# A change to a kernel

A Trainium2 kernel in raw Bass. Each change is traced through the code before it is run; then its result is given, and at the end why.

## The inputs

From the reference program:

~~~python
kernel_name = 'mk_decoder_preln_d2_seqx_r4_6f22cf'
~~~

The reference program's inputs, by name, type and shape:

~~~text
x: float32 [2, 512, 512]
ctx_2048: float32 [2, 1024, 512]
L0_attn_W_in: float32 [2048, 512]
L0_attn_conv_w: float32 [1024, 1024]
L0_attn_W_x: float32 [160, 1024]
L0_attn_W_dt: float32 [1024, 128]
L0_attn_b_dt: float32 [1024]
L0_attn_D: float32 [1024]
L0_attn_W_out: float32 [512, 1024]
L0_xattn_wq: float32 [512, 512]
L0_xattn_bq: float32 [512]
L0_xattn_wkv: float32 [1024, 512]
L0_xattn_bkv: float32 [1024]
L0_xattn_wp: float32 [512, 512]
L0_xattn_bp: float32 [512]
L0_ffn_sw1: float32 [256, 512]
L0_ffn_swg: float32 [256, 512]
L0_ffn_sw2: float32 [512, 256]
L0_ffn_rw1: float32 [16, 256, 128]
L0_ffn_rwg: float32 [16, 256, 128]
L0_ffn_rw2: float32 [16, 128, 256]
L0_ffn_Wg: float32 [16, 512]
L0_ffn_Wdown: float32 [128, 512]
L0_ffn_Wup: float32 [512, 128]
L0_ffn_biases: float32 [16]
L1_attn_qkv_w: float32 [6144, 512]
L1_attn_out_w: float32 [512, 2048]
L1_attn_gate_w: float32 [2048, 512]
L1_attn_norm_w: float32 [2048]
L1_xattn_Wq: float32 [512, 512]
L1_xattn_Wg: float32 [512, 512]
L1_xattn_bg: float32 [512]
L1_xattn_Wkv: float32 [1024, 512]
L1_xattn_Wo: float32 [512, 512]
L1_ffn_gate_w: float32 [2048, 512]
L1_ffn_up_w: float32 [2048, 512]
L1_ffn_down_w: float32 [512, 2048]
~~~

## The kernel

This version passes the check below. Parts that the changes do not touch are left out, as marked.

~~~python
import numpy as np
import concourse.bass as bass
from concourse import mybir
F32 = mybir.dt.float32
BF16 = mybir.dt.bfloat16
U32 = mybir.dt.uint32
F32R = mybir.dt.float32r
ALU = mybir.AluOpType
ACT = mybir.ActivationFunctionType
AX = mybir.AxisListType
P = 128
TOK, DM = 1024, 512
# ... lines 13 to 153 left out
def norm_and_split(c, tag, high, low):
    aggr_done, rstd_done, normed = c.sem(f"{tag}_aggr_done"), c.sem(f"{tag}_rstd_done"), c.sem(f"{tag}_normed")
    turn_and_split(c, tag, high, low, (aggr_done, rstd_done, normed))
def turn_and_split(c, tag, high, low, norm=None):
    nc = c.nc
    turned, high_done, low_done = c.sem(f"{tag}_turned"), c.sem(f"{tag}_high_done"), c.sem(f"{tag}_low_done")
    def tile_of(part, t):
        return part[:, :, t * P:(t + 1) * P]
    with nc.Block() as block:
# ... lines 163 to 167 left out
        def _(dve):
            if norm:
                layernorm_dve(c, tag, *norm)
            for t in range(TT):
                dve.wait_ge(high_done, t + 1)
                nc.vector.tensor_tensor(tile_of(low, t), c.ps[:, t, :].rearrange("p (k t) -> p k t", k=KD),
                                        tile_of(high, t).bitcast(F32), ALU.subtract).then_inc(low_done, 1)
            dve.wait_ge(low_done, TT)
# ... lines 176 to 216 left out
def mixer(c):
# ... lines 218 to 236 left out
    x_low = [c.at(f"a_x_low{n}", [P, KD, BANK], F32R, kb) for n, kb in enumerate((196, 188))]
# ... lines 238 to 242 left out
    high, low, half_set = c.sem("a_high"), c.sem("a_low"), c.sem("a_half_set")
# ... lines 244 to 285 left out
    B_SPLITS = [(in_k, start.wkT[:], [w[:] for w in start.wk_parts]),
# ... lines 287 to 289 left out
    with nc.Block() as block:
        @block.sync
        def _(sp):
# ... lines 293 to 301 left out
            sp.wait_ge(low, len(SPLITS))
# ... lines 303 to 316 left out
        def _(pe):
# ... lines 318 to 320 left out
            for q in range(FIRST):
                pe.wait_ge(low, 2 * (q + 1))
# ... lines 323 to 327 left out
            for m in range(KD):
                for k in range(KI):
                    if k % KHALF == 0:
                        pe.wait_ge(low, 2 * FIRST + 1 + k // KHALF)
# ... lines 332 to 340 left out
            for j, (n, m) in enumerate(JOBS):
# ... lines 342 to 374 left out
        def _(act):
            for loaded, src, dst in SPLITS:
                act.wait_ge(loaded, 16)
                nc.scalar.activation(dst[0], src, ACT.Copy).then_inc(high, 1)
# ... lines 379 to 395 left out
            for j, (n, m) in enumerate(JOBS):
# ... lines 397 to 412 left out
            for loaded, src, dst in B_SPLITS:
                act.wait_ge(loaded, 16)
                nc.scalar.activation(dst[0], src, ACT.Copy).then_inc(b_high, 1)
# ... lines 416 to 424 left out
        def _(dve):
            for i, (_, src, dst) in enumerate(SPLITS):
                dve.wait_ge(high, i + 1)
                nc.vector.tensor_tensor(dst[1], src, dst[0].bitcast(F32), ALU.subtract).then_inc(low, 1)
# ... lines 429 to 445 left out
            for j, (n, m) in enumerate(JOBS):
# ... lines 447 to 485 left out
                def low_start(i):
                    dve.wait_ge(b_high, i + 1)
                    _, src, dst = B_SPLITS[i]
                    nc.vector.tensor_tensor(dst[1], src, dst[0].bitcast(F32), ALU.subtract).then_inc(b_low, 1)
# ... lines 490 to 504 left out
def int8_rows(c, tag, src, ints, scale, n, start=None):
    nc, dve = c.nc, c.nc.vector
    step = c.sem(f"{tag}_step")
    inv = c.at(f"{tag}_inv", [P, n], F32, 50.5)
    nc.vector.tensor_reduce(scale[:], src[:], AX.X, ALU.max, apply_absolute_value=True).then_inc(step, 1)
    dve.wait_ge(step, 1)
    nc.vector.tensor_scalar(scale[:], scale[:], 1.0 / 127.0, 1e-8, ALU.mult, ALU.max).then_inc(step, 1)
    dve.wait_ge(step, 2)
    nc.vector.reciprocal(inv[:], scale[:]).then_inc(step, 1)
    dve.wait_ge(step, 3)
    for j in range(n):
        nc.vector.tensor_scalar(src[:, j, :], src[:, j, :], inv[:, j:j + 1], ROUND, ALU.mult, ALU.add).then_inc(step, 1)
    for j in range(n):
        dve.wait_ge(step, 4 + j)
        last = nc.vector.tensor_scalar(ints[:, j, :], src[:, j, :], -ROUND, None, ALU.add)
# ... lines 520 to 560 left out
def cross_attention(c):
# ... lines 562 to 581 left out
    kS = [c.at(f"b_kS{i}", [P, 4, KEYS], F32R, kb) for i, kb in enumerate((116, 132))]
    qS = [c.at(f"b_qS{i}", [P, 4, BANK], F32R, kb) for i, kb in enumerate((148, 168))]
# ... lines 584 to 615 left out
    SOURCES = ([(xq, xqF, t) for t in range(TT)] + [(wq_int, wqT, m) for m in range(KD)]
# ... lines 617 to 642 left out
    LEAD, TURN_AT = 6, 12
# ... lines 644 to 648 left out
    for slot in range(2 * NSS + 5):
        g, here = slot // SLOTS, len(JOBS)
        if g + 1 < NG and slot % SLOTS == (TURN_AT if g else 13):
# ... lines 652 to 666 left out
    STEPS_AT = {4 * SLOTS + at: step for at, step in
                [(4 + t, ("maxima", t)) for t in range(4)] + [(8, ("scales", 0))] + [(9 + t, ("rounded", t)) for t in range(4)]
                + [(at, ("residual", t)) for t, at in enumerate((21, 23, 25, 29))]
                + [(at, ("stats", t)) for t, at in enumerate((31, 33, 37, 39))]
# ... lines 671 to 689 left out
    def split_rows(sp, g, h):
        s_, rows = g % 2, slice(h * DH, (h + 1) * DH)
        for place, part in enumerate((0, 0, 1)):
            sp.dma_start(kS[s_][place * DH:(place + 1) * DH, h, :].bitcast(F32),
                         k_parts[rows, part, :].bitcast(F32)).then_inc(in_st[s_][h], 16)
        for place, part in enumerate((0, 1, 0)):
# ... lines 696 to 731 left out
    def split_group(pool, g, part):
# ... lines 733 to 739 left out
        src, parts = ((k, k_parts), (q, q_parts))[part % 2]
        if part < 2:
            nc.gpsimd.tensor_copy(parts[:, 0, :], src).then_inc(split_done, 1)
        else:
            pool.wait_ge(split_done, 2 + 4 * (g - 1) + part - 1)
            nc.gpsimd.tensor_tensor(parts[:, 1, :], src, parts[:, 0, :].bitcast(F32), ALU.subtract).then_inc(split_done, 1)
    QJOBS = 2 * KD
    FIRST_AT = {n: list(range(lo, hi)) for n, lo, hi in ((4, 0, 2), (5, 2, 8), (6, 8, 14), (7, 14, 17))}
    with nc.Block() as block:
# ... lines 749 to 802 left out
        def _(pe):
# ... lines 804 to 821 left out
            def turn(j):
                src, _, m = SOURCES[j]
# ... lines 824 to 831 left out
                for k in range(KD):
                    last = nc.tensor.transpose(turned_bank(j)[:, k, :], src[:, m, k * P:(k + 1) * P], c.identb[:])
# ... lines 834 to 868 left out
            for n in range(4, NC):
                units = [(keys, m) for m in range(KD)] + [(values, i) for i in range(PER)]
                jobs = list(FIRST_AT[n])
                for at, (product, i) in enumerate(units):
# ... lines 873 to 1122 left out
        def _(dve):
# ... lines 1124 to 1196 left out
            for n in range(4, NC):
                jobs = list(FIRST_AT[n])
                units = [(None, m) for m in range(KD)] + [(move_value, i) for i in range(PER)]
                for at, (move, i) in enumerate(units):
# ... lines 1201 to 1214 left out
            def rounded(t):
# ... lines 1216 to 1238 left out
            def step(kind, t):
# ... lines 1240 to 1244 left out
                elif kind == "rounded":
                    dve.wait_ge(v_ready, 16)
                    rounded(t)
# ... lines 1248 to 1290 left out
            for slot, here in enumerate(JOBS_AT):
                for j in here:
                    job(j)
                if slot in STEPS_AT:
                    step(*STEPS_AT[slot])
# ... lines 1296 to 1300 left out
            for t in range(4, TT):
                rounded(t)
# ... lines 1303 to 1320 left out
class ExpertsHead:
    E, LAT, HID, SCALE = 16, 128, 256, 2.5
    KH = HID // P
    def __init__(self, c):
        self.c = c
        E, LAT, HID, KH = self.E, self.LAT, self.HID, self.KH
# ... lines 1327 to 1350 left out
        self.w_row = [c.at(f"c_w_row{i}", [P, TOK], F32, kb) for i, kb in enumerate((52, 56))]
# ... lines 1352 to 1356 left out
        self.logit_done, self.prob_done, self.step = (c.sem(f"c_{n}") for n in ("logit_done", "prob_done", "step"))
# ... lines 1358 to 1376 left out
    def load_up(self, sp, which):
        dst, src, loaded = ((self.r1T, "c_r1T", self.in_r1), (self.rgT, "c_rgT", self.in_rg))[which]
        sp.dma_start(dst[:], self.c.dram[src].rearrange("e p n -> p e n")).then_inc(loaded, 16)
# ... lines 1380 to 1443 left out
    def high_weights(self, act, i):
        loaded, src, dst = self.splits[i]
        act.wait_ge(loaded, 16)
        self.c.nc.scalar.activation(dst[0], src, ACT.Copy).then_inc(self.r_high, 1)
# ... lines 1448 to 1465 left out
    def low_weights(self, dve, i):
        _, src, dst = self.splits[i]
        dve.wait_ge(self.r_high, i + 1)
        self.c.nc.vector.tensor_tensor(dst[1], src, dst[0].bitcast(F32), ALU.subtract).then_inc(self.r_low, 1)
    def route(self, dve):
        nc, E, step = self.c.nc, self.E, self.step
        prob, sel, rest, top, total, w = self.prob, self.sel, self.rest, self.top, self.total, self.w
        done = [0]
        def chained(ins):
            done[0] += 1
            ins.then_inc(step, 1)
            dve.wait_ge(step, done[0])
# ... lines 1478 to 1497 left out
def expert_programs(c, head):
    nc = c.nc
    E, LAT, KH = head.E, head.LAT, head.KH
    r1_parts, rg_parts, r2_parts, xl_parts = head.r1_parts, head.rg_parts, head.r2_parts, head.xl_parts
    relu, sq = head.relu, head.sq
    HR, LATE = 4, 2
    h = [c.at(f"c_h{i}", [P, BANK], F32, kb) for i, kb in enumerate((128, 130, 176, 178))]
# ... lines 1505 to 1577 left out
    def gpsimd(pool):
        for j, (e, n, m) in enumerate(UP):
# ... lines 1580 to 1583 left out
    def vector(dve):
# ... lines 1585 to 1589 left out
        for j, (e, n, m) in enumerate(UP):
# ... lines 1591 to 1608 left out
class GatedTensors:
    def __init__(self, c):
# ... lines 1611 to 1627 left out
        self.g_high = [c.at(f"e_g_high{n}", [P, KD, BANK], F32R, kb) for n, kb in enumerate((157, 181))]
# ... lines 1629 to 1729 left out
def linear_attention(c):
# ... lines 1731 to 1745 left out
    w3_parts = [take(f"w3_{part}", [P, 3, KD, P], F32R, 6) for part in ("high", "low")]
# ... lines 1747 to 1757 left out
    ga_parts = [take(f"ga_{part}", [P, SG, TOK], F32R, 8) for part in ("high", "low")]
# ... lines 1759 to 1762 left out
    FR, FSLOTS = 2, 3
# ... lines 1764 to 1780 left out
    f_step, f_scaled, f_ratio, f_rounded, f_rows = (c.sem(f"d_f_{n}") for n in ("step", "scaled", "ratio", "rounded", "rows"))
# ... lines 1782 to 1788 left out
    step, zeroed = c.sem("d_step"), c.sem("d_zeroed")
# ... lines 1790 to 1803 left out
    def pair_weights(sp, p):
        for i, name in enumerate(("d_wq", "d_wk", "d_wg")):
# ... lines 1806 to 1845 left out
    with nc.Block() as block:
# ... lines 1847 to 2070 left out
        def _(act):
            def pair(p, first=0, last=6):
                j = first_job(p)
                for i in range(first, last):
# ... lines 2075 to 2077 left out
                    src = c.ps[:, (j + i) % 2, :]
# ... lines 2079 to 2085 left out
                    if i < 4:
                        dst = (qF, kF)[part][:, tok]
                        nc.scalar.activation(dst, src, ACT.Silu).then_inc(proj_moved, 1)
                    else:
                        nc.scalar.activation(ga[:, p % 2, tok], src, ACT.Sigmoid).then_inc(proj_moved, 1)
# ... lines 2091 to 2158 left out
            for i, (loaded, count, raw, parts) in enumerate(c_splits):
# ... lines 2160 to 2191 left out
        def _(dve):
            nc.vector.memset(S[:], 0.0).then_inc(step, 1)
            nc.vector.memset(ones[:], 1.0)
            dve.wait_ge(step, 1)
            dve.wait_ge(in_c, 48)
            steps = [1]
            f_steps = [0]
            def weight_scales(u):
                src = fw[:, u % FSLOTS, :]
# ... lines 2201 to 2203 left out
                mx_scales(c, f_step, f_steps, f_scaled, src, fscale[:], finv[:], FR)
                for i in range(FR):
                    rows, factor = mx_parts(src, FR)[i], mx_parts(finv[:], FR)[i]
                    dve.wait_ge(f_scaled, FR * u + i + 1)
                    mx_times(nc.vector, rows, factor).then_inc(f_ratio, 1)
            def weight_round(u):
                src = fw[:, u % FSLOTS, :]
# ... lines 2211 to 2213 left out
                mx_round(c, f_step, f_steps, f_rounded, src, faux[:], FR)
                for i in range(FR):
                    rows, factor = mx_parts(src, FR)[i], mx_parts(fscale[:], FR)[i]
# ... lines 2217 to 2242 left out
            def states(p):
# ... lines 2244 to 2246 left out
                for ch in range(CH - 1):
                    for hh in range(2):
# ... lines 2249 to 2255 left out
                        if hh == 0:
                            last.then_inc(step, 1)
                            steps[0] += 1
                    last.then_inc(s_ready, 1)
                    dve.wait_ge(step, steps[0])
# ... lines 2261 to 2322 left out
            low_values(0)
            for i in range(3):
                low_weights(1, i)
            round_weights(2 * UNITS_FIRST - 2)
            for p in range(PAIRS):
                mask_products(p, 0)
                decay_keys(p)
                if p % SG == 0 and p > 0:
                    low_outputs(p // SG - 1)
                if 1 <= p < PAIRS - 1:
                    for b in range(2):
                        low_gated(p - 1, b)
                mask_products(p, 1)
                if p % SG == 0 and p > 0:
                    add_outputs(p // SG - 1)
                if 1 <= p < PAIRS - 1:
                    round_weights(2 if p in (PAIRS - 4, PAIRS - 3) else 1)
                low_weights(p + 2, 0)
                states(p)
                if p == PAIRS - 1:
                    for b in range(2):
                        low_gated(p - 1, b)
                    low_outputs(SUMS - 1)
                low_weights(p + 2, 1)
                if p % GP == GP - 1 and p + 1 < PAIRS:
                    low_values(p // GP + 1)
                if p + 2 < PAIRS:
                    round_weights(1)
                low_weights(p + 2, 2)
                for b in range(2):
                    gate(p, b)
                    if p == PAIRS - 1:
                        low_gated(p, b)
                if p % GP == GP - 1 and p + 1 < PAIRS:
                    round_weights(2 * UNITS_GROUP)
            add_last()
            keys_vector(dve)
FP8_ROUND = 1.5 * 2.0 ** 20
FP8_SMALL = 2.0 ** -6
def mx_parts(ap, n):
    size = ap.shape[-1] // n
    return [ap[:, i * size:(i + 1) * size] for i in range(n)]
def mx_scales(c, step, steps, scaled, src, scale, inv, n):
    dve = vector = c.nc.vector
    srcs, scales, invs = mx_parts(src, n), mx_parts(scale, n), mx_parts(inv, n)
    first = steps[0]
    for i in range(n):
        vector.tensor_reduce(scales[i], srcs[i].rearrange("p (b m) -> p b m", m=MX), AX.X, ALU.max,
                             apply_absolute_value=True).then_inc(step, 1)
    for i in range(n):
        dve.wait_ge(step, first + i + 1)
        vector.tensor_scalar(scales[i], scales[i], 1.0 / 448.0, 1e-30, ALU.mult, ALU.max).then_inc(step, 1)
    for i in range(n):
# ... lines 2376 to 2382 stand in the diff
    for i in range(n):
        vector.tensor_scalar(auxs[i].bitcast(U32), srcs[i].bitcast(U32), 0x7F800000, None, ALU.bitwise_and).then_inc(step, 1)
# ... lines 2385 to 2390 stand in the diff
    for i in range(n):
        dve.wait_ge(step, first + 2 * n + i + 1)
        vector.tensor_tensor(srcs[i], srcs[i], auxs[i], ALU.subtract).then_inc(rounded, 1)
    steps[0] += 3 * n
def mx_times(engine, src, scale):
    blocks = src.rearrange("p (b m) -> p b m", m=MX)
    return engine.tensor_tensor(blocks, blocks, scale.unsqueeze(2).to_broadcast(list(blocks.shape)), ALU.mult)
def mx_feed_forward(c):
    nc = c.nc
    INTER = 2048
    NCH, UNIT = INTER // BANK, 2 * DM
    STEPS, LAG, HR, XU = NCH * TT, TT, TT, TT // 2
    def parts(name, shape, kb, size):
        return [c.at(f"f_{name}_high", shape, F32R, kb), c.at(f"f_{name}_low", shape, F32R, kb + size)]
    gT = parts("gT", [P, 2, KD, BANK], 52, 16)
    uT = parts("uT", [P, 2, KD, BANK], 84, 16)
    dT = parts("dT", [P, 2, KD, DM], 116, 16)
    raw = [c.at(f"f_{name}_turned", [P, 2, KD, BANK], F32, kb) for name, kb in (("gT", 68), ("uT", 100), ("dT", 132))]
    scale = c.at("f_scale", [P, 4, UNIT // MX], F32, 148)
    inv = c.at("f_inv", [P, 4, UNIT // MX], F32, 148.5)
    w = c.at("f_w", [P, 2, KD * DM], F32, 149)
    xF = [c.at("f_x_high", [P, KD, TOK], F32R, 16), c.at("f_x_low", [P, KD, TOK], F32R, 165)]
    h = c.at("f_h", [P, HR, BANK], F32, 181)
    silu = c.at("f_silu", [P, 2, BANK], F32, 197)
    aux = c.at("f_aux", [P, UNIT], F32, 201)
    aux_first = c.at("f_aux_first", [P, UNIT], F32, 92)
    shift = c.at("f_shift", [P, TT], F32, 50.75)
    hF = parts("hF", [P, 2, KD, P], 32, 4)
# ... lines 2419 to 2425 stand in the diff
        first = KD * j + 2 * (t % 2)
        return [first, first + 1] if n > 0 and 3 * n + 2 <= j < len(FJOBS) else []
    SCALED_AT = {4: [0], 5: [1], 6: [2]} | {2 * u + 1: [u] for u in range(3, STEPS // 2)}
    ROUNDED_AT = {2 * u + 6: [u] for u in range(STEPS // 2 - 3)} | {STEPS - 2 + i: [STEPS // 2 - 4 + i] for i in range(1, 4)}
    def h_turns(s):
        if s < LAG:
            return []
# ... lines 2433 to 2443 stand in the diff
    w_turned, w_high_done, w_low_done = (c.sem(f"f_{n}") for n in ("w_turned", "w_high_done", "w_low_done"))
    in_w = [c.sem(f"f_in_w{i}") for i in range(2)]
    step, scaled, ratio, rounded, quantised = (c.sem(f"f_{n}") for n in ("step", "scaled", "ratio", "rounded", "quantised"))
    turned, high_done, low_done = c.sem("f_turned"), c.sem("f_high_done"), c.sem("f_low_done")
    g_done, u_done, silu_done, h_done, out_done, added = (c.sem(f"f_{n}") for n in (
        "g_done", "u_done", "silu_done", "h_done", "out_done", "added"))
    norm = TileNorm(c, "f")
    e = c.gated
    ST, W = e.ST, e.W
    in_wo = c.sem("e_in_wo")
    kv_done, kv_ready = c.sem("e_kv_done"), c.sem("e_kv_ready")
    q_done, q_exp, q_min, q_ready = (c.sem(f"e_{n}") for n in ("q_done", "q_exp", "q_min", "q_ready"))
    gate_done, gate_ready = c.sem("e_gate_done"), c.sem("e_gate_ready")
    den_done, z_shifted, z_ready, z_high, z_low, spread_done, gz_done, num_done, ag_done = (
        c.sem(f"e_{n}") for n in ("den_done", "z_shifted", "z_ready", "z_high", "z_low", "spread_done", "gz_done", "num_done",
                                  "ag_done"))
    in_heads, in_headsT, headsT_ready = c.sem("e_in_heads"), c.sem("e_in_headsT"), c.sem("e_headsT_ready")
    e_out_done, e_added = c.sem("e_out_done"), c.sem("e_added")
    wo_high, wo_low, g_high, g_low, g_low_pool, shifted = (c.sem(f"e_{n}") for n in (
        "wo_high", "wo_low", "g_high", "g_low", "g_low_pool", "shifted"))
    BY_POOL = (4, 5)
    w_high, w_low = c.sem("e_w_high"), c.sem("e_w_low")
    ex_turned, ex_high, ex_low = c.sem("e_x_turned"), c.sem("e_x_high"), c.sem("e_x_low")
    SPLITS = [(e.wqT, e.wq_parts), (e.wgT, e.wg_parts)]
    JOBS = [(n, m) for n in range(2) for m in range(KD)]
    NJ = len(JOBS)
    def tokens(n):
        return slice(n * BANK, (n + 1) * BANK)
    def unit_rows(u):
        if u < XU:
            return xn[:, u * UNIT:(u + 1) * UNIT]
        t = 2 * (u - XU) % HR
        return h[:, t:t + 2, :].rearrange("p t n -> p (t n)")
    def turn_rows(e):
        if e[0] == "w":
            return w[:, e[1] // KD % 2, e[1] % KD * DM:(e[1] % KD + 1) * DM]
        return c.xn[:, e[1], :] if e[0] == "x" else h[:, e[1] % HR, :]
    def turn_parts(e):
        if e[0] == "x":
            return [p_[:, :, e[1] * P:(e[1] + 1) * P] for p_ in xF]
        if e[0] == "w":
            return weight_parts(e[1])
        return [p_[:, e[1] % 2, :, :] for p_ in hF]
    def weight_parts(i):
        name, n = FJOBS[i // KD]
        into = {"f_g": gT, "f_u": uT, "f_d": dT}[name]
        return [p_[:, n % 2, :, i % KD * P:(i % KD + 1) * P] for p_ in into]
    def w_count(i):
        return i if i < W_FIRST else i - (W_SECOND - W_FIRST)
    def turned_weights(i):
        name, n = FJOBS[i // KD]
        return raw[("f_g", "f_u", "f_d").index(name)][:, n % 2, :, i % KD * P:(i % KD + 1) * P]
    def turn_bank(e):
        return c.ps[:, TURN_AT[e] % 2, :].rearrange("p (k o) -> p k o", k=KD)
# ... lines 2498 to 2506 left out
    with nc.Block() as block:
        @block.sync
        def _(sp):
# ... lines 2510 to 2513 left out
            for j in range(len(FJOBS)):
                if 4 <= j < 7:
                    sp.wait_ge(turned, TURN_AT[("w", KD * (j - 1) - 1)] + 1)
# ... lines 2517 to 2521 left out
            for t in range(TT):
                sp.wait_ge(added, STEPS - TT + t + 1)
# ... lines 2524 to 2526 left out
        def _(pool):
            def ratios(u):
                pool.wait_ge(scaled, 2 * (u + 1))
                mx_times(nc.gpsimd, unit_rows(u), inv[:, u % 4, :]).then_inc(ratio, 1)
            def products(u):
                pool.wait_ge(rounded, 2 * (u + 1))
                mx_times(nc.gpsimd, unit_rows(u), scale[:, u % 4, :]).then_inc(quantised, 1)
            def lows(units):
                for i in units:
                    pool.wait_ge(w_high_done, w_count(i) + 1)
                    high_, low_ = weight_parts(i)
                    nc.gpsimd.tensor_tensor(low_, turned_weights(i), high_.bitcast(F32), ALU.subtract).then_inc(w_low_done, 1)
            pool.wait_ge(wo_high, 1)
            for k in range(KD):
                nc.gpsimd.tensor_tensor(e.wo_parts[1][:, k, :], e.woT[:, k, :], e.wo_parts[0][:, k, :].bitcast(F32),
                                        ALU.subtract).then_inc(wo_low, 1)
            for t in range(2):
                norm.root_pool(pool, t)
            for j in BY_POOL:
                pool.wait_ge(g_high, j + 1)
                high_, low_, gated_ = gated_parts(j)
                nc.gpsimd.tensor_tensor(low_, gated_, high_.bitcast(F32), ALU.subtract).then_inc(g_low_pool, 1)
            for t in range(2, TT):
                norm.root_pool(pool, t)
                pool.wait_ge(norm.rstd_done, t + 1)
                nc.gpsimd.tensor_scalar(shift[:, t:t + 1], c.mv[:, t, 0:1], c.rstd[:, t:t + 1], -1.0, ALU.mult, ALU.mult).then_inc(shifted, 1)
            for s in range(STEPS + LAG):
                for u in ROUNDED_AT.get(s, []):
                    products(XU + u)
                lows(w_turns(s) if s < STEPS else [])
                for u in SCALED_AT.get(s, []):
                    ratios(XU + u)
        @block.vector
        def _(dve):
            steps = [0]
            def low(e):
                i, (high, low_) = TURN_AT[e], turn_parts(e)
                dve.wait_ge(high_done, i + 1)
                nc.vector.tensor_tensor(low_, turn_bank(e), high.bitcast(F32), ALU.subtract).then_inc(low_done, 1)
            def turn_weights(units):
                for i in units:
                    name, n = FJOBS[i // KD]
                    if i % KD == 0:
                        dve.wait_ge(in_w[i // KD % 2], 16 * (i // KD // 2 + 1))
                        if name == "f_d" and n >= 2:
                            dve.wait_ge(out_done, TT * (n - 1))
                        elif n >= 2:
                            dve.wait_ge(g_done, TT * (n - 1))
                            dve.wait_ge(u_done, TT * (n - 1))
                    nc.vector.transpose(turned_weights(i).rearrange("p k (c o) -> p c k o", o=MX),
                                        w[:, i // KD % 2, i % KD * DM:(i % KD + 1) * DM]
                                        .rearrange("p (c k i) -> p c k i", k=KD, i=MX)).then_inc(w_turned, 1)
            def unit_scales(u):
                if u >= XU:
                    dve.wait_ge(h_done, 2 * (u - XU) + 2)
                else:
                    dve.wait_ge(norm.normed, 2 * u + 2)
                if u >= 4:
                    dve.wait_ge(quantised, u - 3)
                mx_scales(c, step, steps, scaled, unit_rows(u), scale[:, u % 4, :], inv[:, u % 4, :], 2)
# ... lines 2587 to 2597 stand in the diff
            def inverse(b):
                dve.wait_ge(den_done, b + 1)
                nc.vector.tensor_scalar(e.z[:, b, :], c.ps[0:16, b, :], 1e-6, None, ALU.add).then_inc(z_shifted, 1)
                dve.wait_ge(z_shifted, b + 1)
                nc.vector.reciprocal(e.z[:, b, :], e.z[:, b, :]).then_inc(z_ready, 1)
            def low_inverse(b):
                dve.wait_ge(z_high, b + 1)
                nc.vector.tensor_tensor(e.z_parts[1][:, b, :], e.z[:, b, :], e.z_parts[0][:, b, :].bitcast(F32),
                                        ALU.subtract).then_inc(z_low, 1)
            def gate_over_z(j):
                b, m = JOBS[j]
                dve.wait_ge(gate_ready, j + 1)
                dve.wait_ge(spread_done, j + 1)
                if j >= 2:
                    dve.wait_ge(ag_done, j - 1)
                nc.vector.tensor_tensor(e.gz[:, j % 2, :], c.ps[:, j % 2, :], e.gF[:, m, tokens(b)], ALU.mult).then_inc(gz_done, 1)
            def low_turned(i):
                high_, low_ = weight_parts(i)
                dve.wait_ge(w_high_done, w_count(i) + 1)
                nc.vector.tensor_tensor(low_, turned_weights(i), high_.bitcast(F32), ALU.subtract).then_inc(w_low_done, 1)
            def gated(j):
                b, m = JOBS[j]
                dve.wait_ge(gz_done, j + 1)
                dve.wait_ge(num_done, j + 1)
                nc.vector.tensor_tensor(e.gF[:, m, tokens(b)], c.ps[:, 2 + j % 2, :], e.gz[:, j % 2, :], ALU.mult).then_inc(ag_done, 1)
            def add_gated(t):
                dve.wait_ge(e_out_done, t + 1)
                nc.vector.tensor_tensor(c.x[:, t, :], e_out_bank(t), c.x[:, t, :], ALU.add).then_inc(e_added, 1)
            def measure(t):
                dve.wait_ge(e_added, t + 1)
                norm.measure_dve(dve, t)
            def low_gated(j):
                dve.wait_ge(g_high, j + 1)
                high_, low_, gated_ = gated_parts(j)
                nc.vector.tensor_tensor(low_, gated_, high_.bitcast(F32), ALU.subtract).then_inc(g_low, 1)
            def low_weights(i):
                raw, parts_ = SPLITS[i]
                dve.wait_ge(w_high, i + 1)
                nc.vector.tensor_tensor(parts_[1][:], raw[:], parts_[0][:].bitcast(F32), ALU.subtract).then_inc(w_low, 1)
            low_weights(0)
            for b in range(2):
                for t in range(4 * b, 4 * b + 4):
                    dve.wait_ge(ex_high, t + 1)
                    nc.vector.tensor_tensor(e_tile(e.x_parts[1], t), e_bank(t), e_tile(e.x_parts[0], t).bitcast(F32),
                                            ALU.subtract).then_inc(ex_low, 1)
                dve.wait_ge(kv_done, b + 1)
                dve.wait_ge(in_heads, 16)
                for m in range(KD):
                    col = m % 2 * W
                    nc.vector.tensor_tensor(e.kv[:, b, m, :], c.ps[:, 2 * b + m // 2, col:col + P], e.blocks[:],
                                            ALU.mult).then_inc(kv_ready, 1)
                    nc.vector.tensor_scalar(e.ksum[:, b, m, :], e.heads[:, m, :], c.ps[:, 2 * b + m // 2, col + P:col + W],
                                            None, ALU.mult).then_inc(kv_ready, 1)
            low_weights(1)
            for j, (n, m) in enumerate(JOBS):
                dve.wait_ge(q_exp, j + 1)
                nc.vector.scalar_tensor_tensor(e.qF[:, m, tokens(n)], c.ps[:, 4 + j % 2, :], 0.0, e.ex[:, j % 2, :],
                                               ALU.max, ALU.add).then_inc(q_ready, 1)
                if j == 4:
                    inverse(0)
                elif j == 5:
                    low_inverse(0)
            for i in range(NJ // 2):
                units = range(KD * i, KD * (i + 1)) if i < 2 else []
                turn_weights(units)
                if i == 0:
                    inverse(1)
                    low_inverse(1)
                elif i == 3:
                    for t in range(2):
                        add_gated(t)
                        measure(t)
                    for t in range(2):
                        norm.scale_by_blocks(dve, t)
                    unit_scales(0)
                for j in (2 * i, 2 * i + 1):
                    gate_over_z(j)
                for j in (2 * i, 2 * i + 1):
                    gated(j)
                for u in units:
                    low_turned(u)
                if i == 1:
                    for j in range(KD):
                        low_gated(j)
            for j in range(KD, NJ):
                if j not in BY_POOL:
                    low_gated(j)
            for t in (2, 3):
                add_gated(t)
                measure(t)
            unit_round(0)
            add_gated(4)
            measure(4)
            unit_scales(1)
            add_gated(5)
            measure(5)
            for t in (6, 7):
                add_gated(t)
            unit_round(1)
            for t in (6, 7):
                measure(t)
            for s in range(STEPS + LAG):
                if s in (2, 4):
# ... lines 2701 to 2710 stand in the diff
                    dve.wait_ge(u_done, s + 1)
                    if s >= HR:
                        dve.wait_ge(turned, TURN_AT[("h", s - HR)] + 1)
                    nc.vector.tensor_tensor(by_blocks(h[:, s % HR, :]), in_order(c.ps[:, 4 + s % 2, :]),
                                            in_order(silu[:, s % 2, :]), ALU.mult).then_inc(h_done, 1)
                    if s == 0:
                        unit_scales(2)
                    for u in SCALED_AT.get(s, []):
                        unit_scales(XU + u)
                if s >= LAG:
                    d = s - LAG
                    dve.wait_ge(out_done, d + 1)
                    if d >= TT:
                        dve.wait_ge(added, d - TT + 1)
                    nc.vector.tensor_tensor(c.x[:, d % TT, :], c.ps[:, 6 + d % 2, :], c.x[:, d % TT, :], ALU.add).then_inc(added, 1)
        @block.tensor
        def _(pe):
            def turn(e):
                i = TURN_AT[e]
                if e[0] == "w":
                    pe.wait_ge(in_w[e[1] // KD % 2], 16 * (e[1] // KD // 2 + 1))
                else:
                    pe.wait_ge(quantised, (0 if e[0] == "x" else XU) + e[1] // 2 + 1)
                if i >= 2:
                    pe.wait_ge(low_done, i - 1)
                for k in range(KD):
                    last = nc.tensor.matmul(c.ps[:, i % 2, k * P:(k + 1) * P], turn_rows(e)[:, k * P:(k + 1) * P], c.ident[:],
                                            start=k == 0, stop=k == KD - 1, is_transpose=True)
                last.then_inc(turned, 1)
            def take_high(e):
                pe.wait_ge(negated, 1)
                pe.wait_ge(high_done, TURN_AT[e] + 1)
                nc.tensor.matmul(turn_bank(e), neg_ident[:], turn_parts(e)[0], start=False, stop=True,
                                 skip_group_check=True).then_inc(lowered, 1)
            def up(s, bank, wT, freed, done, units):
                n, t = s // TT, s % TT
# ... lines 2747 to 2752 stand in the diff
                        for r in units:
                            take_high(r)
                    last = product_of_parts(nc, c.ps[:, bank, :], [x[:, k, t * P:(t + 1) * P] for x in xF],
                                            [p_[:, n % 2, k, :] for p_ in wT], k == 0, k == KD - 1)
                last.then_inc(done, 1)
            def turn_token_rows(t):
                if t >= 4:
                    pe.wait_ge(ex_low, t - 3)
                for k in range(KD):
                    last = nc.tensor.transpose(c.ps[:, 4 + t % 4, k * P:(k + 1) * P], c.xn[:, t, k * P:(k + 1) * P], c.ident[:])
                last.then_inc(ex_turned, 1)
            def denominators(b):
                pe.wait_ge(q_ready, KD * (b + 1))
                for m in range(KD):
                    last = nc.tensor.matmul(c.ps[0:16, b, :], e.ksum[:, b, m, :], e.qF[:, m, tokens(b)],
                                            start=m == 0, stop=m == KD - 1)
                last.then_inc(den_done, 1)
            def spread_inverse(j):
                b, m = JOBS[j]
                pe.wait_ge(z_low, b + 1)
                if j >= 2:
                    pe.wait_ge(gz_done, j - 1)
                for part in range(2):
                    last = nc.tensor.matmul(c.ps[:, j % 2, :], e.headsT[:, m, :], e.z_parts[part][:, b, :],
                                            start=part == 0, stop=part == 1)
                last.then_inc(spread_done, 1)
            def numerator(j):
                b, m = JOBS[j]
                if j >= 2:
                    pe.wait_ge(ag_done, j - 1)
                nc.tensor.matmul(c.ps[:, 2 + j % 2, :], e.kv[:, b, m, :], e.qF[:, m, tokens(b)],
                                 start=True, stop=True).then_inc(num_done, 1)
            for b in range(2):
                for m in range(KD):
                    turn_token_rows(KD * b + m)
                    for s in range(ST // 2):
                        t = b * ST // 2 + s
                        last = nc.tensor.matmul(c.ps[:, 2 * b + m // 2, m % 2 * W:(m % 2 + 1) * W],
                                                e.kf[:, t, m * P:(m + 1) * P], e.v[:, t, m, :],
                                                start=s == 0, stop=s == ST // 2 - 1)
                last.then_inc(kv_done, 1)
            for j, (n, m) in enumerate(JOBS):
                if j >= 2:
                    pe.wait_ge(q_ready, j - 1)
                pe.wait_ge(w_low, 1)
                pe.wait_ge(ex_low, TT)
                for k in range(KD):
                    last = product_of_parts(nc, c.ps[:, 4 + j % 2, :], [w_[:, k, m * P:(m + 1) * P] for w_ in e.wq_parts],
                                            [x[:, k, tokens(n)] for x in e.x_parts], k == 0, k == KD - 1)
                last.then_inc(q_done, 1)
                if j == 4:
                    pe.wait_ge(kv_ready, 2 * NJ)
                    denominators(0)
# ... lines 2806 to 2835 left out
                    denominators(1)
                gate(2 * i + 1)
                if i == 0:
                    pe.wait_ge(headsT_ready, 1)
                    pe.wait_ge(z_shifted, 2)
                for j in (2 * i, 2 * i + 1):
                    spread_inverse(j)
                for j in (2 * i, 2 * i + 1):
                    numerator(j)
                if i == 2:
                    pe.wait_ge(q_ready, NJ)
                    pe.wait_ge(in_wo, 16)
                if i >= 2:
                    for t in (2 * i - 4, 2 * i - 3):
                        project(t)
            pe.wait_ge(gate_ready, NJ)
            for t in range(4, TT):
                project(t)
            pe.wait_ge(ag_done, NJ)
            for s in range(STEPS + LAG):
                for r in h_turns(s):
                    turn(r)
                if s < STEPS:
                    n, t = s // TT, s % TT
                    pe.wait_ge(low_done, TURN_AT[("x", t)] + 1)
                    if n == 1:
                        pe.wait_ge(low_done, TURN_AT[("w", W_SECOND - 1)] + 1)
                    else:
                        pe.wait_ge(w_low_done, w_count(KD * (3 * n + 2) - 1) + 1)
                    up(s, 2 + s % 2, gT, silu_done, g_done, TURNED_AT.get(2 * s, []))
                    if s < 2:
                        pe.wait_ge(e_added, TT - 1 + s)
                    up(s, 4 + s % 2, uT, h_done, u_done, TURNED_AT.get(2 * s + 1, []))
                if s >= LAG:
                    d = s - LAG
                    if d // TT == 0:
                        pe.wait_ge(low_done, TURN_AT[("w", 3 * KD - 1)] + 1)
                    else:
                        pe.wait_ge(w_low_done, w_count(KD * (3 * (d // TT) + 3) - 1) + 1)
                    pe.wait_ge(low_done, TURN_AT[("h", d)] + 1)
                    if d == 0:
                        pe.wait_ge(e_added, TT)
                    if d >= 2:
                        pe.wait_ge(added, d - 1)
                    for k in range(KD):
                        last = product_of_parts(nc, c.ps[:, 6 + d % 2, :], [p_[:, d % 2, k, :] for p_ in hF],
                                                [p_[:, d // TT % 2, k, :] for p_ in dT], k == 0, k == KD - 1)
                    last.then_inc(out_done, 1)
        @block.scalar
        def _(act):
            def high(e):
                act.wait_ge(turned, TURN_AT[e] + 1)
                if e[0] == "h" and e[1] >= 2:
                    act.wait_ge(out_done, e[1] - 1)
                nc.scalar.activation(turn_parts(e)[0], turn_bank(e), ACT.Copy).then_inc(high_done, 1)
            def low(e):
                act.wait_ge(lowered, TURN_AT[e] + 1)
                nc.scalar.activation(turn_parts(e)[1], turn_bank(e), ACT.Copy).then_inc(low_done, 1)
            def high_turned(i):
                act.wait_ge(w_turned, w_count(i) + 1)
                nc.scalar.activation(weight_parts(i)[0], turned_weights(i), ACT.Copy).then_inc(w_high_done, 1)
            def high_weights(i):
                raw, parts_ = SPLITS[i]
                nc.scalar.activation(parts_[0][:], raw[:], ACT.Copy).then_inc(w_high, 1)
            def high_inverse(b):
                act.wait_ge(z_ready, b + 1)
                nc.scalar.activation(e.z_parts[0][:, b, :], e.z[:, b, :], ACT.Copy).then_inc(z_high, 1)
            high_weights(0)
            nc.scalar.activation(neg_ident[:], c.ident[:], ACT.Copy, scale=-1.0).then_inc(negated, 1)
            for t in range(TT):
                act.wait_ge(ex_turned, t + 1)
                nc.scalar.activation(e_tile(e.x_parts[0], t), e_bank(t), ACT.Copy).then_inc(ex_high, 1)
            high_weights(1)
            for j in range(NJ):
                act.wait_ge(q_done, j + 1)
                if j >= 2:
                    act.wait_ge(q_ready, j - 1)
                nc.scalar.activation(e.ex[:, j % 2, :], c.ps[:, 4 + j % 2, :], ACT.Relu, scale=-1.0).then_inc(q_min, 1)
                act.wait_ge(q_min, j + 1)
                nc.scalar.activation(e.ex[:, j % 2, :], e.ex[:, j % 2, :], ACT.Exp, scale=-1.0).then_inc(q_exp, 1)
                if j == 5:
                    high_inverse(0)
                    act.wait_ge(in_headsT, 16)
                    nc.scalar.activation(e.headsT[:], e.headsT_raw[:], ACT.Copy).then_inc(headsT_ready, 1)
            def high_gated(j):
                high_, _, gated_ = gated_parts(j)
                act.wait_ge(ag_done, j + 1)
                nc.scalar.activation(high_, gated_, ACT.Copy).then_inc(g_high, 1)
            def scale(t):
                act.wait_ge(shifted, t - 1)
                nc.scalar.activation(by_blocks(c.xn[:, t, :]), in_order(c.x[:, t, :]), ACT.Identity, bias=shift[:, t:t + 1],
                                     scale=c.rstd[:, t:t + 1]).then_inc(norm.normed, 1)
            act.wait_ge(in_wo, 16)
            nc.scalar.activation(e.wo_parts[0][:], e.woT[:], ACT.Copy).then_inc(wo_high, 1)
            for j, (n, m) in enumerate(JOBS):
                act.wait_ge(gate_done, j + 1)
                nc.scalar.activation(e.gF[:, m, tokens(n)], c.ps[:, 6 + j % 2, :], ACT.Sigmoid,
                                     bias=e.bg[:, m:m + 1]).then_inc(gate_ready, 1)
                if j == 1:
                    high_inverse(1)
                if j in (1, 3):
                    for i in range(2 * j - 2, 2 * j + 2):
                        high_turned(i)
                if j == 3:
                    for i in range(KD):
                        high_gated(i)
            for j in range(KD, NJ):
                high_gated(j)
            def split(units):
                for r in units:
                    high(r)
                for r in units:
                    low(r)
# ... lines 2949 to 2952 left out
            for s in range(STEPS + LAG):
                split(TURNED_AT.get(2 * s, []))
                for r in h_turns(s):
                    high(r)
                if s < STEPS:
# ... lines 2958 to 2965 left out
                split(TURNED_AT.get(2 * s + 1, []))
# ... lines 2967 to 3036 left out
~~~

## The check

Each version is built for the chip and then run in the instruction-level simulator with its race detector on. The run must end, and the outputs must be finite and agree with the reference within bounds. A version can fail by a data race, a semaphore race, a deadlock, NaN or inf, wrong values, a read of memory that it has not written, or a refusal by the build. The simulator fills memory that was never written with NaN and refuses most reads of bytes that still belong to an earlier tile.

## Change 1, to the kernel above

~~~diff
--- before.py
+++ after.py
@@ -2376,7 +2376,7 @@
         dve.wait_ge(step, first + n + i + 1)
         vector.reciprocal(invs[i], scales[i]).then_inc(scaled, 1)
     steps[0] += 2 * n
-def mx_round(c, step, steps, rounded, src, aux, n):
+def mx_round(c, step, steps, rounded, src, aux, n, between=None):
     dve = vector = c.nc.vector
     srcs, auxs = mx_parts(src, n), mx_parts(aux, n)
     first = steps[0]
@@ -2385,6 +2385,8 @@
     for i in range(n):
         dve.wait_ge(step, first + i + 1)
         vector.tensor_scalar(auxs[i], auxs[i], FP8_SMALL, FP8_ROUND, ALU.max, ALU.mult).then_inc(step, 1)
+    if between is not None:
+        between()
     for i in range(n):
         dve.wait_ge(step, first + n + i + 1)
         vector.tensor_tensor(srcs[i], srcs[i], auxs[i], ALU.add).then_inc(step, 1)
@@ -2419,7 +2421,8 @@
     xn = c.xn[:].rearrange("p t n -> p (t n)")
     W_FIRST, W_SECOND = 2 * KD, 5 * KD
     TURNED_AT = ({hs: [("w", W_FIRST + 2 * i), ("w", W_FIRST + 2 * i + 1)] for i, hs in enumerate((0, 1, 2, 4, 8, 9))}
-                 | {4 * i + 3: [("x", 2 * i + 2), ("x", 2 * i + 3)] for i in range(3)})
+                 | {4 * i + 3: [("x", 2 * i + 2), ("x", 2 * i + 3)] for i in range(3)}
+                 | {2 * STEPS - 1: [("h", STEPS - LAG)]})
     def w_turns(s):
         n, t = s // TT, s % TT
         j = 3 * n + 1 + t // 2
@@ -2433,11 +2436,11 @@
         if s < STEPS:
             return [("h", s - LAG)]
         ahead = s - LAG + 1
-        return ([("h", ahead - 1)] if s == STEPS else []) + ([("h", ahead)] if ahead < STEPS else [])
+        return [("h", ahead)] if ahead < STEPS else []
     FIRST = [("x", 0), ("x", 1)]
     TURNS = list(FIRST)
     for s in range(STEPS + LAG):
-        TURNS += TURNED_AT.get(2 * s, []) + TURNED_AT.get(2 * s + 1, []) + h_turns(s)
+        TURNS += h_turns(s) + TURNED_AT.get(2 * s, []) + TURNED_AT.get(2 * s + 1, [])
     TURN_AT = {e: i for i, e in enumerate(TURNS)}
     neg_ident = c.at("f_neg_ident", [P, P], F32R, 205.5)
     negated, lowered = c.sem("f_negated"), c.sem("f_lowered")
@@ -2587,11 +2590,11 @@
                 if u < XU:
                     dve.wait_ge(scaled, 2 * (u + 1))
                     mx_times(nc.vector, unit_rows(u), inv[:, u % 4, :]).then_inc(ratio, 1)
-            def unit_round(u):
+            def unit_round(u, between=None):
                 dve.wait_ge(ratio, u + 1)
                 if u >= 1:
                     dve.wait_ge(rounded, 2 * u)
-                mx_round(c, step, steps, rounded, unit_rows(u), (aux_first if u == 0 else aux)[:], 2)
+                mx_round(c, step, steps, rounded, unit_rows(u), (aux_first if u == 0 else aux)[:], 2, between)
                 if u < XU:
                     dve.wait_ge(rounded, 2 * (u + 1))
                     mx_times(nc.vector, unit_rows(u), scale[:, u % 4, :]).then_inc(quantised, 1)
@@ -2701,10 +2704,13 @@
                     unit_round(1 + s // 2)
                 if s == 2:
                     unit_scales(3)
-                for r in h_turns(s):
+                for r in h_turns(s) if s != STEPS + 2 else []:
                     low(r)
                 for u in ROUNDED_AT.get(s, []):
-                    unit_round(XU + u)
+                    if s == STEPS + 1:
+                        unit_round(XU + u, lambda: low(h_turns(STEPS + 2)[0]))
+                    else:
+                        unit_round(XU + u)
                 turn_weights(w_turns(s) if s < STEPS else [])
                 if s < STEPS:
                     dve.wait_ge(silu_done, s + 1)
@@ -2747,6 +2753,8 @@
                 if s >= 2:
                     pe.wait_ge(freed, s - 1)
                 for r in units:
+                    if r[0] == "h":
+                        pe.wait_ge(low_done, TURN_AT[r])
                     turn(r)
                 for k in range(KD):
                     if k == 2:
~~~

### Trace

1. The diff, hunk by hunk.
- `mx_round` gains `between`, called after the second loop (max/mult of `auxs`) and before the third.
- `TURNED_AT` gains key `2 * STEPS - 1` with `("h", STEPS - LAG)`.
- `h_turns` drops its extra entry at `s == STEPS`.
- `TURNS` puts `h_turns(s)` ahead of the two `TURNED_AT` lists. This touches bank parity and the targets of `turned`, `high_done`, `low_done` and `lowered`.
- DVE `unit_round` passes `between` on.
- The DVE loop skips `low` at `s == STEPS + 2` and runs it inside the rounding at `s == STEPS + 1`.
- PE `up` adds `pe.wait_ge(low_done, TURN_AT[r])` for an h unit.

2. Constants. TT = 1024/128 = 8, NCH = 2048/512 = 4, STEPS = 32, LAG = 8, HR = 8, XU = 4, KD = 4. The new key is 63, so its place is the second `up` of s = 31, and its entry is h24. `h_turns(8)` = h0, `h_turns(31)` = h23, `h_turns(32)` = h25 only, `h_turns(38)` = h31, `h_turns(39)` = []. Each of h0 to h31 appears exactly once.

3. Indices. FIRST gives x0 and x1, at 0 and 1. The keys 0, 1, 2, 4, 8, 9 give 12 weight turns, w8 to w19. The keys 3, 7, 11 give x2 to x7. That makes 2 + 12 + 6 = 20 entries, and all of them fall at s <= 5, before any h. So h0 is 20, h23 is 43, h24 is 44, h25 is 45 and h31 is 51. Does swapping the concatenation shift an old index? No: no old `TURNED_AT` key shares an s with a nonempty `h_turns`. At s = 31 the new order is h23 then h24, which is the order in which PE runs `for r in h_turns(s)` and then `up`. Banks: h23 uses 1, h24 uses 0, h25 uses 1.

4. PE at s = 31: can `turn(("h", 24))` start? It waits for `low_done` >= 44, which is the 20 early lows plus h0 to h23. DVE `low(h23)` runs in its iteration s = 31 ahead of the `u_done` wait, and needs `high_done` >= 44. ACT makes that in `for r in h_turns(s): high(r)` at s = 31. No part of this needs the second `up`. `turn` also waits for `quantised` >= 4 + 12 + 1 = 17. Unit 16 (h24, h25) is rounded at s = 30 by `ROUNDED_AT` {2u+6: u = 12}, and its product is issued by Pool at s = 30. The turn proceeds and `turned` becomes 45.

5. ACT at s = 31, last line of the iteration: `split(TURNED_AT.get(2 * s + 1, []))` now receives h24. `high(h24)` waits for `turned` >= 45 and `out_done` >= 23. The latter is met by d = 22 in PE's s = 30, the last reader of hF slot 0. It copies bank 0 to `hF[0][:, 0]`, and `high_done` becomes 45.

6. PE at k == 2 runs `take_high(h24)`. It waits for `negated` >= 1 and `high_done` >= 45, both reachable. Its matmul takes `neg_ident` (128 by 128) and `hF[0][:, 0]` (512 columns) into bank 0 with `start=False`. Are the operands legal? Both are F32R in SBUF with one full bank as output, the same form as for the x turns. Then `.then_inc(lowered, 1)`.

7. ACT then runs `low(h24)`: `act.wait_ge(lowered, TURN_AT[e] + 1)`, that is `lowered` >= 45. What raises `lowered`? Only `take_high` does. It is called on the `units` of `up`, and the first two entries need a call too, in lines left out ahead of the loop. The printed loop turns h units through `for r in h_turns(s): turn(r)`, and no `take_high` follows. Their low part is DVE's `low`, which increments `low_done` and not `lowered`.
Count:
- after x0 and x1: 2.
- after the 18 entries at keys 0 to 11: 20. There the wait target TURN_AT + 1 matches the count, since those entries sit contiguously from index 0 (the last is index 19, target 20).
- h0 to h23 add 0.
- h24 adds 1, giving 21.
The wait wants 45.

8. Could the rest supply the missing 24? The printed PE main loop after s = 31 has no `TURNED_AT` entry beyond key 63, so no later `take_high` exists. Lines 2806 to 2835 are left out, but they precede the loop and serve gates, projection and the FIRST turns. The printed ACT waits for indices 0 to 19 are matched by one call each. The diff changes neither `take_high`, nor ACT's `low`, nor the counters. Nothing shown closes the gap of 24.

9. Consequence. ACT stops inside iteration s = 31, so `low_done` stays at 44. PE finishes `up` and at s = 32 runs `turn(h25)`, which needs `low_done` >= 44 and passes. It then reaches d = 24 with `pe.wait_ge(low_done, TURN_AT[("h", d)] + 1)` = 45. DVE's `low` for s = 32 covers h25 and waits for `high_done` >= 46, which ACT would have to raise after its blocked wait. PE, DVE and ACT all stop, and SP waits for `added` that never comes. The Trainium skill's hang page names an unsatisfiable set of semaphore waits as a usual cause of a kernel-level hang, and this is one.

10. The remaining places. At s = 33, `unit_round(19, ...)` calls `low(h27)` between its loops. Would that alone deadlock? It waits for `high_done` >= 48. ACT `high(h27)` needs `out_done` >= 26, so d = 25 in PE's s = 33. That needs `low_done` >= 46 and `added` >= 24, both made by DVE before. PE's `turn(h27)` needs `quantised` >= 18 and `low_done` >= 46. No dependence on unit 19 appears, so it would be sound. `low(h26)` at s = 33 comes earlier, so the order of `low_done` is kept. The callback changes neither `step` nor `aux`. No new buffer is allocated.

11. Weighing. The reordering of TURNS, the bank parity, the slot reuse in hF and the callback all hold. The new h24 entry mixes an index-based target (45) with a counter that counts only `take_high` calls (21). This is met on every schedule, before any output of d = 24 could be wrong. The forecast is a hang with ACT on `lowered`.

Verdict before the run: it deadlocks (chance of passing: 3 in 100).

### Result

The version deadlocked.

~~~text
DeadlockException: Deadlock detected!
simulate(): machine quiescent with 9 timeline(s) still parked — deadlock:
  Core 0: ACT is stuck at I-19593 (Activation, kernel.py:2901): f_lowered (Sem102) is 21 and must be >= 45. Everything found on this core that adds to it has run; PE I-18978 (Matmult, kernel.py:2749) is the last in program order.
  Core 0: DVE is stuck at I-16842 (TensorTensor, kernel.py:2568): f_high_done (Sem114) is 45 and must be >= 46. ACT I-19596 (Activation, kernel.py:2898) would add 1, but comes 2 instructions after I-19593, where ACT is stuck; 6 more instructions would add to it.
  Core 0: PL is stuck at I-15792 (TensorTensor, kernel.py:2399): f_rounded (Sem111) is 36 and must be >= 38. DVE I-16856 (TensorTensor, kernel.py:2395) would add 1, but comes 8 instructions after I-16842, where DVE is stuck; 3 more instructions would add to it.
  Core 0: PE is stuck at I-19008 (EventSemaphore, just before kernel.py:191): f_low_done (Sem115) is 44 and must be >= 45. ACT I-19593 (Activation, kernel.py:2901) would add 1, but ACT is stuck at it; 7 more instructions would add to it.
  Core 0: SP is stuck at I-15620 (DMACopy, kernel.py:2527): f_added (Sem121) is 24 and must be >= 25. DVE I-16861 (TensorTensor, kernel.py:2731) would add 1, but comes 11 instructions after I-16842, where DVE is stuck; 7 more instructio
~~~

## Trying a fix

Step 7 found it: ACT waits for f_lowered to reach 45, while the count ends at 21, and PE, DVE, PL and SP queue behind it. The repair must subtract the 24 earlier h turns, which never call take_high, from the wait in ACT's low.

~~~diff
--- before.py
+++ after.py
@@ -2898,5 +2898,5 @@
                 nc.scalar.activation(turn_parts(e)[0], turn_bank(e), ACT.Copy).then_inc(high_done, 1)
             def low(e):
-                act.wait_ge(lowered, TURN_AT[e] + 1)
+                act.wait_ge(lowered, TURN_AT[e] + 1 - (e[1] if e[0] == "h" else 0))
                 nc.scalar.activation(turn_parts(e)[1], turn_bank(e), ACT.Copy).then_inc(low_done, 1)
             def high_turned(i):
~~~

For h24 the wait becomes 45 - 24 = 21, exactly the increment of its own take_high; w and x entries keep their targets. ACT then raises low_done to 45 and makes high(h25), which orders DVE's later low. The remaining risk is the code not yet run: the mixed ACT and DVE increments of low_done, and low(h27) inside the last rounding. Their waits trace soundly, so a pass is likely. Chance of passing: 90 in 100.

The patched version passed the check.

The pass confirms that a target of 21 lets ACT go on and that the rest completes with correct values; the patched version was not run on a chip. The patch cures the fault: the wait still follows h24's own `take_high`. It gives up no overlap and no part of the change. "must subtract" is too strong: an index counting `take_high` calls alone would serve. No other printed place has the slip, and `- e[1]` suits only an h entry that all lower h entries precede without `take_high`.

## Why change 1 failed

The rule comes from the code and the message: a wait's target must be reachable by that semaphore's own increments. Before the change, ACT's `low` served only x and w entries, whose indices 0 to 19 all had a `take_high`, so index and count agreed. A chip would hang too, as the Trainium skill's page on debugging hangs lists unsatisfiable semaphore waits as a cause; not run there.

The trace in hindsight. The forecast was right, by the real cause. Step 7 decided it, and step 9 named the stops of ACT, PE, DVE and SP. It left out Pool, which the message shows waiting for `rounded` behind DVE. Step 10 is false in "both made by DVE before": `low_done` >= 46 also counts h24's increment, which ACT's `low` makes, the very one that is stuck; only `added` >= 24 is wholly DVE's. Step 7 relied on left-out lines for the calls of x0 and x1, and the reported count confirms them. The patched version settles that the callback in `unit_round` and the reordered `TURNS` complete in the simulator.

To carry over. When an entry moves to another engine's path, recount each semaphore that path waits on: a target of index plus one from a shared list, with no offset, fits only while each entry up to that one adds one to that semaphore.
